# A change to a kernel

A Trainium2 kernel in raw Bass. Each change is traced through the code before it is run; then its result is given, and at the end why.

## The inputs

The reference program's inputs, by name, type and shape:

~~~text
x: float32 [8, 128, 128]
ctx_1024: float32 [8, 128, 128]
L0_attn_wq: float32 [1024, 128]
L0_attn_wk: float32 [1024, 128]
L0_attn_wv: float32 [1024, 128]
L0_attn_wo: float32 [128, 1024]
L0_xattn_Wq: float32 [128, 128]
L0_xattn_bq: float32 [128]
L0_xattn_Wk: float32 [128, 128]
L0_xattn_bk: float32 [128]
L0_xattn_Wv: float32 [128, 128]
L0_xattn_bv: float32 [128]
L0_ffn_Wg: float32 [128, 8]
L0_ffn_bg: float32 [8]
L0_ffn_We: float32 [128, 128]
L0_ffn_be: float32 [128]
L1_attn_W_attn: float32 [128, 384]
L1_attn_b_attn: float32 [384]
L1_attn_W_proj: float32 [128, 128]
L1_attn_b_proj: float32 [128]
L1_xattn_Wq: float32 [128, 128]
L1_xattn_Wk: float32 [128, 128]
L1_xattn_Wv: float32 [128, 128]
L1_ffn_w_gate: float32 [512, 128]
L1_ffn_w_up: float32 [512, 128]
L1_ffn_w_down: float32 [128, 512]
~~~

## The kernel

This version passes the check below. Parts that the changes do not touch are left out, as marked.

~~~python
from contextlib import ExitStack
import concourse.bass as bass
from concourse import mybir
ALU = mybir.AluOpType
ACT = mybir.ActivationFunctionType
F32 = mybir.dt.float32
F32R = mybir.dt.float32r
F16 = mybir.dt.float16
BF16 = mybir.dt.bfloat16
I32 = mybir.dt.int32
AX_X = mybir.AxisListType.X
P = 128
NB = 8
NTOK = NB * P
H = 16
DH0 = 64
G = 8
DH1 = 8
INNER = 512
NE = 8
NPAIR = NB // 2
TP = 2 * P
HP = 2 * H
# ... lines 24 to 29 stand in the diff
B0 = (0, 3, 6, 0, 4)
LAST = tuple(b + n - 1 for b, n in zip(B0, N))
MIDS, LATES = (0, 1, 2), (3, 4)
GROUP = tuple(g for g in MIDS for _ in range(N[g]))
NQ = NPAIR * QP
AHEAD = 5
TICKS0 = NQ + 3
T1 = NQ
SCALE0 = DH0 ** -0.5
SCALE1 = DH1 ** -0.5
SCALEX = P ** -0.5
EPS = 1e-5
MAGIC = 1.5 * 2.0 ** 23
MASKED = -1e30
EDGE = 32
# ... lines 45 to 51 stand in the diff
    with ExitStack() as ctx:
        def sb(name, shape, dt=F32):
            return ctx.enter_context(nc.sbuf_tensor(name, shape, dt))
        def sem(name):
            return ctx.enter_context(nc.semaphore(name))
# ... lines 57 to 68 left out
        V = sb("V", [P, 2, HP, VW])
        PT = sb("PT", [P, SLOTS_PT, 512])
        On = sb("On", [P, HP, DH0])
        OT = sb("OT", [P, 2, G, P])
        En = sb("En", [P, H, P], F16)
        rowmax = sb("rowmax", [P, P])
        MR = sb("MR", [P, 2, P], F16)
        ident = sb("ident", [P, P])
        ident_b = sb("ident_b", [P, P], BF16)
        maskq = sb("maskq", [P, P], BF16)
        maskk = sb("maskk", [P, P], BF16)
# ... lines 80 to 86 left out
        rec = sb("rec", [P, 2, H])
# ... lines 88 to 98 left out
        rot_s = sb("rot_s", [P, 4, P])
        decay_s = sb("decay_s", [P, P])
        wgu_s = sb("wgu_s", [P, 2 * INNER])
        wdn_s = sb("wdn_s", [P, INNER])
# ... lines 103 to 108 stand in the diff
        def part(i, n=4096):
            return arena[:, i * n:(i + 1) * n]
        def flat(x):
            return x.rearrange("p a b -> p (a b)")
# ... lines 113 to 126 stand in the diff
        kph, kpl, qph, qpl = (VNh[:, i * NTOK:(i + 1) * NTOK] for i in range(4))
        def two(first, offset, n, where=af):
            return dict(zip(LATES, (where[:, x + first:x + first + n] for x in (0, offset))))
        def ring(both):
# ... lines 131 to 134 left out
        kx1, vx1, x5r = (dict(zip(LATES, (af[:, i * 512:(i + 1) * 512], OTf[:, i * 512:(i + 1) * 512])))
# ... lines 136 to 138 left out
        hi, hT = (ring(two(8192 + i * 1024, 12288, 1024, ab)) for i in range(2))
# ... lines 140 to 142 left out
        def down_bank(b):
            return (4, 5, 2, 3)[b - B0[-1]] if b >= B0[-1] else 5
        def late_of(b):
            return LATES[b >= B0[-1]]
        def half(x, h):
            return x[:, h * TP:(h + 1) * TP]
        def pair(h):
            return slice(B0[-1] + 2 * h, B0[-1] + 2 * h + 2)
        wob = flat(wo[:]).bitcast(BF16)
        wgu_i, wdn_i = wob[:, 0:2 * INNER], wob[:, 2 * INNER:3 * INNER]
        def head(buf, n):
            return buf[:, n * P:(n + 1) * P]
        def by_column(buf, i):
            v = buf.rearrange("p (n a g t) -> p a g n t", a=2, g=G, t=8)
            return v[:, :, 2 * (i % 4):2 * (i % 4) + 2, :, :]
        def bank(i):
            return PS[:, i, :]
        named = {}
        def s(name):
# ... lines 162 to 168 stand in the diff
        PJ = ((0, 1, 2), (3, 4), (5, 6), (7, 8), (9,), (10,), (11,), ())
        def next_projection(t, k):
            banks = PJ[t % QP]
            return ((t // QP + 1, banks[k]),) if t < NQ - QP and k < len(banks) else ()
        def quad_bank(Q):
            return 3 if Q in (1, 3) else 2
        def z_max(b):
            return 4 * b - 3 if b else 0
# ... lines 177 to 188 left out
        def plan(kind, g, places):
            for place in places.split():
                at, i = place.split(":")
                t, k = at.split(".")
# ... lines 193 to 204 left out
        TAIL = (("scores", 0), ("whole", 2), ("ln", 1), ("rot", 0), ("norm", 1), ("decay", 0), ("product", 3),
                ("turn", 1), ("sum", 0), ("add", 0), ("rot", 1), ("q", 1), ("norm", 2), ("decay", 1), ("quant", 0),
# ... lines 207 to 217 left out
        for u in range(TICKS1):
            for uses, at in ((q_use, 0), (k_use, 5)):
                for b in range(NB):
                    if 0 <= u - at - u1(b) < 4:
                        uses[b, u - at - u1(b)] = len(q_use) + len(k_use)
# ... lines 223 to 233 left out
        def _(sp):
            sp.dma_start(xT[:, 0:TP], x_T[:, 0:TP]).then_inc(s("ld_x"), 16)
            for name, i, w in (("ld_wk", 0, wk0), ("ld_wq", 1, wq0), ("ld_wv", 2, wv0)):
                if i == 2:
                    sp.dma_start(xT[:, TP:NTOK], x_T[:, TP:NTOK]).then_inc(s("ld_x_rest"), 16)
# ... lines 239 to 244 stand in the diff
                sp.dma_start(wgu_s[:], wgu).then_inc(s("ld_late"), 16)
                sp.dma_start(wdn_s[:], wdn).then_inc(s("ld_late"), 16)
            def load_rest():
                sp.dma_start(cT[:], ctx_T).then_inc(s("ld_ctx"), 16)
                for dst, src in ((wx0[:, 0, :], xwq0), (wx0[:, 1, :], xwk0), (wx0[:, 2, :], xwv0),
# ... lines 250 to 252 left out
                                 (rot_s[:], rot)):
                    sp.dma_start(dst, src).then_inc(s("ld_ctx"), 16)
                for dst, src in ((bvx0[:], xbv0.partition_broadcast(P)), (wge_s[:], wge),
                                 (bge_s[:], bge.partition_broadcast(P)),
                                 (w1[:, 0:2, :], wqk1), (w1[:, 2, :], wv1), (b1[:], bqk1),
                                 (bv1_s[:], bv1.partition_broadcast(P)), (wp1_s[:], wp1),
                                 (bp1_s[:], bp1.partition_broadcast(P)), (decay_s[:], decay)):
                    sp.dma_start(dst, src).then_inc(s("ld_mid"), 16)
# ... lines 261 to 269 stand in the diff
                    load_rest()
                for h in range(2):
                    sp.wait_ge(*((pj_free[1], 6 * (p - 1) + 5 + h) if p else (s("vn_in"), 2 * h + 2)))
                    sp.dma_start(v_piece[2 * p + h].rearrange("n (t c) d -> (n t) (c d)", t=8), v_half(h))\
                        .then_inc(s(f"v_out{h}"), 16)
                for h in range(2):
                    sp.wait_ge(s(f"v_out{h}"), 16 * (p + 1))
                    if p >= 2:
                        sp.wait_ge(s("pv_done"), QP * (p - 1))
                    for t in range(8):
# ... lines 280 to 285 stand in the diff
                for i, x in enumerate((Kst[h], Qst[h])):
                    sp.dma_start(x[EDGE:P].rearrange("p n t -> p (n t)"), later[i, :, 0:H * N[h] * P])\
                        .then_inc(s(f"stack_in{h}"), 16)
                for hi_or_lo, slot, src in (("kp_hi", 0, kph), ("kp_lo", 1, kpl)):
                    sp.wait_ge(s(hi_or_lo), h + 1)
                    sp.dma_start(k_piece[h][slot], src[:, cols]).then_inc(s("k_out"), 16)
                for hi_or_lo, slot, src in (("qp_hi", 0, qph), ("qp_hi", 2, qph), ("qp_lo", 1, qpl)):
                    sp.wait_ge(s(hi_or_lo), h + 1)
                    sp.dma_start(q_piece[h][slot], src[:, cols]).then_inc(s("q_out"), 16)
                sp.wait_ge(s("k_out"), 32 * (h + 1))
                for r in range(2):
                    sp.dma_start(rows(Kst[h], r), k_piece[h].rearrange("i (d n) t -> (i d) (n t)", d=DH1))\
                        .then_inc(s(f"stack_in{h}"), 16)
                sp.wait_ge(s("q_out"), 48 * (h + 1))
                for r in range(2):
                    sp.dma_start(rows(Qst[h], r), q_piece[h][r:r + 2].rearrange("i (d n) t -> (i d) (n t)", d=DH1))\
                        .then_inc(s(f"stack_in{h}"), 16)
            for b in (n for what, n in TAIL if what in ("end3", "end")):
                if b < B0[-1]:
                    sp.wait_ge(*normalised(3, 2, b))
                else:
                    sp.wait_ge(s("x_end"), b - B0[-1] + 1)
                sp.dma_start(out[b], xt[:, b, :]).then_inc(s("out_sem"), 16)
            sp.wait_ge(s("out_sem"), 16 * NB)
        def tok(x, n=4):
            return x[:, 0:n * P].rearrange("p (b d) -> p b d", b=n)
        def tokens(x, g):
            return x[:, B0[g] * P:(B0[g] + N[g]) * P]
        def batches(x, g):
            return x[:, B0[g]:B0[g] + N[g]]
# ... lines 316 to 318 left out
        def _(pool):
            step = [0]
            ts, tt = nc.gpsimd.tensor_scalar, nc.gpsimd.tensor_tensor
            def link(ins):
                step[0] += 1
                ins.then_inc(s("pool_step"), 1)
# ... lines 325 to 364 stand in the diff
                ts(batches(shift, g), batches(mv, g)[:, :, 0], -1.0, None, ALU.mult)
                link(ts(v, batches(mv, g)[:, :, 1], EPS, None, ALU.add))
                link(tt(r, v, mhalf[:, 0:N[g]], ALU.pow))
                tt(batches(shift, g), batches(shift, g), r, ALU.mult)\
                    .then_inc(s(f"rstd{g}"), 1)
            def add_bias(g, k, bias, event):
                pool.wait_ge(s(f"xn{g}"), N[g] * (k + 1))
                tt(tok(tokens(tB, g), N[g]), batches(xt, g), bias.unsqueeze(1).broadcast_to([P, N[g], P]), ALU.add)\
                    .then_inc(s(event), 1)
            def ternary(n):
                src, dst = ((wgu_s[:, 0:INNER], wgu_i[:, 0:INNER]),
                            (wgu_s[:, INNER:2 * INNER], wgu_i[:, INNER:2 * INNER]), (wdn_s[:], wdn_i[:]))[n]
                link(ts(src, src, wscl[:, 4 + n:5 + n], MAGIC, ALU.mult, ALU.add))
                link(ts(src, src, MAGIC + 1.0, MAGIC - 1.0, ALU.min, ALU.max))
                ts(dst, src, MAGIC, None, ALU.subtract).then_inc(s("w_int"), 1)
            def mid(g, i):
# ... lines 381 to 386 left out
                if i == 4 and g == 2:
                    pool.wait_ge(s("w_scale"), 1)
                    pool.wait_ge(s("turn_done"), 8 * NPAIR)
# ... lines 390 to 410 left out
            def hidden_out(b):
                pool.wait_ge(s("h_scale"), b + 1)
                ts(sm8[:, 6, b:b + 1], hs[:, 2 * (late_of(b) - 3) + b % 2, 1:2], wscl[:, 2:3], None, ALU.mult)\
                    .then_inc(s("h_out"), 1)
            def tail(what, n):
# ... lines 416 to 422 left out
                    hidden_out(n)
                if what == "plus" and n >= B0[-1]:
                    root(n + 1, slice(n, n + 1))
# ... lines 426 to 432 stand in the diff
        def _(pe):
            mm, turn = nc.tensor.matmul, nc.tensor.transpose
            def tiles(g, dst, lhsT, rhs, shared=False):
                for b in range(N[g]):
                    c = slice(b * P, (b + 1) * P)
                    m = mm(dst[:, c], lhsT[:, c], rhs if shared else rhs[:, c], start=True, stop=True)
                return m
            def project(p, i):
                w, slot = i // 4, i % 2
                at = projected_at(p, i)
                if p == 0:
# ... lines 444 to 446 left out
                    if i >= 8:
                        pe.wait_ge(s("qk_lo"), i - 3)
                elif p > 1 or i >= 2:
                    pe.wait_ge(pj_free[slot], 6 * (p - 1) + i // 2)
                elif i == 0:
                    pe.wait_ge(s("lo_pool"), 5)
                if i >= 8:
                    h, cols = (i - 8) // 2, slice((i % 2) * 512, (i % 2) * 512 + 512)
                    x = slice(p * TP + h * P, p * TP + (h + 1) * P)
                    mm(bank(at), xh[:, x], w0l[:, 2, cols], start=True, stop=False)
                    mm(bank(at), xl[:, x], w0h[:, 2, cols], start=False, stop=False)
                    mm(bank(at), xh[:, x], w0h[:, 2, cols], start=False, stop=True).then_inc(s("proj_done"), 1)
                    return
                for gi in range(2):
                    g = slice((2 * (i % 4) + gi) * P, (2 * (i % 4) + gi + 1) * P)
                    dst = bank(at)[:, gi * TP:(gi + 1) * TP]
                    x = slice(p * TP, (p + 1) * TP)
                    mm(dst, w0l[:, w, g], xh[:, x], start=True, stop=False)
                    mm(dst, w0h[:, w, g], xl[:, x], start=False, stop=False)
                    m = mm(dst, w0h[:, w, g], xh[:, x], start=False, stop=True)
                m.then_inc(s("proj_done"), 1)
# ... lines 468 to 494 stand in the diff
                pe.wait_ge(s("exp_done"), Q + 1)
                pe.wait_ge(*v_there(p, q))
# ... lines 497 to 503 stand in the diff
                            first, n = (2 * j + a) * VW, 2 * j + h
                            m = mm(bank(4)[h * 64:h * 64 + 64, first:first + VN_COLS],
                                   PT[:, Q % SLOTS_PT, n * P + a * 64:n * P + a * 64 + 64],
                                   V[:, p % 2, 4 * q + n, 0:VN_COLS], start=True, stop=True)
                m.then_inc(s("pv_done"), 1)
            def turn_max(b):
                z = z_max(b)
                if z:
                    pe.wait_ge(s("turn_free"), z)
# ... lines 513 to 515 left out
                turn(bank(5)[0:H, 0:P], rowmax[:, b * H:(b + 1) * H], ident[:]).then_inc(s("turn_done"), 1)
            def turn_out(o):
                pe.wait_ge(s("turn_free"), z_out(o))
# ... lines 519 to 522 left out
                m.then_inc(s("turn_done"), 1)
            def project_out(b):
                pe.wait_ge(s("turn_free"), z_y(b))
                if b == 0:
                    pe.wait_ge(s("ld_wo"), 32)
                for g in range(G):
                    m = mm(bank(5)[:, 0:P], OT[:, b % 2, g, :], wo[:, g, :], start=(g == 0), stop=(g == G - 1))
                m.then_inc(s("turn_done"), 1)
# ... lines 531 to 533 left out
            def turn_x(g, k, at):
                for b in range(N[g]):
                    pe.wait_ge(*normalised(g, k, b))
                    m = turn(bank(at)[:, b * P:(b + 1) * P], xt[:, B0[g] + b, :], ident[:])
                m.then_inc(s(f"pe_x{g}"), 1)
                return
            def mid(g, i):
                if i == 0:
# ... lines 542 to 546 left out
                    mm(part_of(bank(6), g), wx0[:, 1, :], tokens(cT, g), start=True, stop=True).then_inc(s("pe_kx0"), 1)
# ... lines 548 to 551 left out
                if i == 4:
                    pe.wait_ge(s("vx0"), g + 1)
                    pe.wait_ge(s(f"xT{g}"), 1)
                    mm(part_of(bank(7), g), wx0[:, 0, :], tokens(xT, g), start=True, stop=True).then_inc(s("pe_q0"), 1)
# ... lines 556 to 568 left out
                if i == 13:
# ... lines 570 to 572 left out
                    for b in range(N[g]):
                        m = mm(bank(6 + b // 2)[:, (b % 2) * 256:(b % 2) * 256 + P + NE],
# ... lines 575 to 578 left out
                if i == 19:
                    pe.wait_ge(s(f"xT{g}"), 3)
                    mm(part_of(bank(7), g), w1[:, 1, :], tokens(xT, g), start=True, stop=True).then_inc(s("pe_k1a"), 1)
                if i == 20:
                    mm(part_of(bank(6), g), w1[:, 0, :], tokens(xT, g), start=True, stop=True).then_inc(s("pe_q1a"), 1)
                if i == 21:
                    pe.wait_ge(s("kp_lo"), g + 1)
                    tiles(g, part_of(bank(7), g), tokens(xT, g), w1[:, 2, :], True).then_inc(s("pe_v1a"), 1)
            def scores1(w, b, q, of_keys):
                if w >= 3:
# ... lines 589 to 594 stand in the diff
                    pe.wait_ge(s("mr1_done"), b + 1)
                t = slice((b - B0[g]) * P, (b - B0[g] + 1) * P)
                K, Q, dst = Kst[g], Qst[g], bank(w % 3)
                for h in range(4):
                    n, part_ = 4 * q + h, dst[:, h * P:(h + 1) * P]
                    if of_keys:
                        mm(part_, K[:, n, t], Q[:, n, t], start=(h == 0), stop=False)
                        mm(part_, En[:, n, :], MR[:, b % 2, :], start=False, stop=False)
                    else:
                        mm(part_, Q[:, n, t], K[:, n, t], start=(h == 0), stop=False)
                m = mm(dst.rearrange("p (h t) -> p h t", h=4)[:, :, 0:EDGE], ident_b[:],
                       (maskk if of_keys else maskq)[:, 0:EDGE].unsqueeze(1).broadcast_to([P, 4, EDGE]),
                       start=False, stop=True)
                m.then_inc(s("scores1_done"), 1)
            def weigh1(b, q):
                v, w = 4 * b + q, k_use[b, q]
                pe.wait_ge(s1_free[w % 3], w // 3 + 1)
                if q == 0:
                    pe.wait_ge(s("ve_done"), GROUP[b] + 1)
                    if b:
                        pe.wait_ge(s("o1_out"), b)
# ... lines 616 to 622 stand in the diff
                for b in range(NB):
                    if 0 <= u - u1(b) < 4:
                        scores1(q_use[b, u - u1(b)], b, u - u1(b), False)
                    if u - u1(b) == 4:
                        w = q_use[b, 3]
                        pe.wait_ge(s1_free[w % 3], w // 3 + 1)
                        for at, read in ((10, "on1_done"), (11, "onT1_done"), (12, "res1_done")):
                            outs = len([c for c in range(NB) if u1(c) + at < u])
                            if outs:
                                pe.wait_ge(s(read), outs)
                        if b:
                            pe.wait_ge(s("mr1_done"), b)
                        turn(bank(4)[0:H, 0:P], rowmax[:, b * H:(b + 1) * H], ident[:])\
                            .then_inc(s("pe_mt1"), 1)
# ... lines 637 to 639 left out
            def outputs(u):
# ... lines 641 to 643 left out
                for b in range(NB):
                    steps = out_step(b, u)
                    if steps:
                        pe.wait_ge(s("mr1_done"), len([c for c in range(NB) if u1(c) + 4 <= u]))
# ... lines 648 to 657 left out
                    if 2 in steps:
                        pe.wait_ge(s("onT1_done"), b + 1)
                        mm(bank(4)[:, P:2 * P], OnT1, wp1_s[:], start=True, stop=True).then_inc(s("pe_y1"), 1)
            def late(g, i):
                if i == 0:
                    pe.wait_ge(s("turn_free"), 8 * NPAIR)
# ... lines 664 to 666 left out
                    mm(part_of(bank(LBANKS[2]), g), wx1[:, 3, :], tokens(cT, g), start=True, stop=True).then_inc(s("pe_k1"), 1)
# ... lines 668 to 671 left out
                if i == 4:
# ... lines 673 to 675 left out
                    mm(part_of(bank(LBANKS[2]), g), wx1[:, 1, :], tokens(xT, g), start=True, stop=True).then_inc(s("pe_q"), 1)
# ... lines 677 to 707 left out
            def turn_hidden(b):
                g = late_of(b)
                pe.wait_ge(s("h_int"), b + 1)
                if b:
                    pe.wait_ge(s("res_f1"), min(b, B0[-1]))
# ... lines 713 to 723 left out
            def tail(what, n):
                g = LATES[-1]
                if what == "kv":
# ... lines 727 to 729 left out
                    mm(bank(LBANKS[2]), wx1[:, 3, :], tokens(cT, g), start=True, stop=True).then_inc(s("pe_k1"), 1)
                    tiles(g, bank(LBANKS[0]), tokens(cT, g), wx1[:, 4, :], True).then_inc(s("pe_vx1"), 1)
                if what == "turn":
# ... lines 733 to 736 left out
                    for b in range(2):
                        m = turn(bank(2 + n)[:, b * P:(b + 1) * P], xt[:, B0[g] + 2 * n + b, :], ident[:])
                    m.then_inc(s("pe_x4"), 1)
                if what == "q":
                    pe.wait_ge(s("x4T"), n + 1)
                    for w in range(2):
                        m = mm(half(bank(n), w), wx1[:, w, :], half(tokens(xT, g), n), start=True, stop=True)
                    m.then_inc(s("pe_q4"), 1)
                if what == "scores":
                    pe.wait_ge(s("k1_rot"), 2)
                    pe.wait_ge(s("q4_rot"), n + 1)
                    for b in range(2 * n, 2 * n + 2):
                        c = slice(b * P, (b + 1) * P)
                        m = mm(bank(2 + n)[:, (b % 2) * P:(b % 2 + 1) * P], kx1[g][:, c], lA[g][:, c], start=True, stop=True)
                    m.then_inc(s("pe_s4"), 1)
                if what == "sum":
                    pe.wait_ge(s("s4"), n + 1)
                    for b in range(2 * n, 2 * n + 2):
                        c = slice(b * P, (b + 1) * P)
                        m = mm(bank(n)[:, (b % 2) * P:(b % 2 + 1) * P], lD[g][:, c], vx1[g][:, c], start=True, stop=True)
# ... lines 757 to 771 left out
                    down(n)
            def run(t, k):
                for kind, g, i in TICKS.get((t, k), ()):
# ... lines 775 to 784 stand in the diff
                if t < NQ:
                    scores_k(t)
                if t % 4 == 3 and t < NQ - 1:
                    turn_max(t // 4 + 1)
# ... lines 789 to 795 stand in the diff
                if 1 <= t <= NQ:
                    weigh(t - 1)
                project_next(t, 2)
# ... lines 799 to 801 left out
                if t + AHEAD < NQ:
# ... lines 803 to 816 left out
        def _(act):
            fn = nc.scalar.activation
            def upper_weights(w):
                for j in range(2):
                    act.wait_ge(s(("ld_wk", "ld_wq", "ld_wv")[w] + str(j)), 16)
                    cols = slice(512 * j, 512 * j + 512)
# ... lines 823 to 827 left out
            def empty_projection(p, i):
                at = projected_at(p, i)
                src = bank(at).rearrange("p (g n t) -> p g n t", g=2, t=8)
                act.wait_ge(s("proj_done"), NPROJ * p + i + 1)
                if i < 8:
                    if p >= 2:
                        act.wait_ge(s("sk_done"), QP * (p - 1))
                    dst = by_column((KA, QS)[i // 4][p % 2][0:64, :], i)
                    for a in range(2):
                        m = fn(dst[:, a], src[a * 64:(a + 1) * 64], ACT.Copy)
                    m.then_inc(s("qk_hi"), 1)
                else:
# ... lines 840 to 842 left out
                    fn(v_half(h)[:, (i % 2) * 512:(i % 2) * 512 + 512], bank(at), ACT.Copy)\
                        .then_inc(s("vn_in") if p == 0 else pj_free[i % 2], 1)
            def exp0(Q):
                act.wait_ge(s("sk_done"), Q + 1)
                if Q >= SLOTS_PT:
                    act.wait_ge(s("pv_done"), Q - SLOTS_PT + 1)
                fn(PT[:, Q % SLOTS_PT, :], bank(3), ACT.Exp, scale=SCALE0).then_inc(s("exp_done"), 1)
            def place_out(o):
                b = o // 2
                act.wait_ge(s("turn_done"), z_out(o) + 1)
                src = bank(5).rearrange("p (m g t) -> p m g t", m=8, g=G)
                dst = OT[:, b % 2, :, :].rearrange("p g (m t) -> p m g t", t=8)
                if b >= 2 and o % 2 == 0:
                    act.wait_ge(s("turn_done"), z_y(b - 2) + 1)
                fn(dst[:, 8 * (o % 2):8 * (o % 2) + 8], src, ACT.Copy).then_inc(s("turn_free"), 1)
# ... lines 858 to 865 left out
            def copy_x(g, k, at):
                act.wait_ge(s(f"pe_x{g}"), k + 1)
                fn(tokens(xT, g), part_of(bank(at), g), ACT.Copy).then_inc(s(f"xT{g}"), 1)
# ... lines 869 to 997 left out
            for t in range(TICKS0):
                empty_next(t, 0)
                if t < NQ:
# ... lines 1001 to 1018 left out
        def _(dve):
            step = [0]
            V_ = nc.vector
            tt, ts, stt = V_.tensor_tensor, V_.tensor_scalar, V_.scalar_tensor_tensor
            def link(ins):
                step[0] += 1
                ins.then_inc(s("dve_step"), 1)
                dve.wait_ge(s("dve_step"), step[0])
            def over(x, n, width):
                return x.unsqueeze(1).broadcast_to([P, n, width])
            def across(x, n, width):
                return x.unsqueeze(2).broadcast_to([P, n, width])
            dve.wait_ge(s("hi"), 1)
            tt(xl[:, 0:TP], xT[:, 0:TP], xh[:, 0:TP].bitcast(F32), ALU.subtract).then_inc(s("lo"), 1)
            for j in range(2):
                cols = slice(512 * j, 512 * j + 512)
                dve.wait_ge(s("hi"), j + 2)
                tt(w0l[:, 0, cols], w0[:, 0, cols], w0h[:, 0, cols].bitcast(F32), ALU.subtract)\
                    .then_inc(s("lo"), 1)
# ... lines 1038 to 1044 stand in the diff
            def maxima(Q):
# ... lines 1046 to 1062 stand in the diff
                dve.wait_ge(s("pv_done"), Q + 1)
                if Q >= QP:
                    dve.wait_ge(s("turn_done"), z_out((Q - QP) // 2) + 1)
                link(V_.reciprocal(rec[:, Q % 2, 0:4], o[:, :, DH0]))
                tt(On[:, n:n + 4, :], o[:, :, 0:DH0], across(rec[:, Q % 2, 0:4], 4, DH0), ALU.mult)\
                    .then_inc(s("norm_done"), 1)
            def add_out(b):
                if b == 0:
                    dve.wait_ge(s("ld_wo"), 32)
                dve.wait_ge(s("turn_done"), z_y(b) + 1)
                tt(res[:, b, :], bank(5)[:, 0:P], xt[:, b, :], ALU.add).then_inc(s("turn_free"), 1)
# ... lines 1074 to 1077 left out
            def moments(g, k, *last):
                if last:
                    dve.wait_ge(*last)
                for b in range(B0[g], B0[g] + N[g]):
                    m = V_.bn_stats(stats[:, b, :], res[:, b, :])
                link(m)
                for b in range(B0[g], B0[g] + N[g]):
                    m = V_.bn_aggr(mv[:, b, :], stats[:, b, :])
                m.then_inc(s(f"moments{g}"), 1)
            def variance(bs):
                for b in range(bs.start, bs.stop):
                    m = V_.bn_stats(stats[:, b, :], res[:, b, :])
                link(m)
                for b in range(bs.start, bs.stop):
                    m = V_.bn_aggr(mv[:, b, :], stats[:, b, :])
                link(m)
                ts(nwt[:, 0, bs], mv[:, bs, 1], EPS, None, ALU.add).then_inc(s("variance"), 1)
            def centre(n, bs):
                dve.wait_ge(s("root"), n)
                for b in range(bs.start, bs.stop):
                    m = ts(xt[:, b, :], res[:, b, :], mv[:, b, 0:1], rstd[:, b:b + 1], ALU.subtract, ALU.mult)
                return m
            def mid(g, i):
                hb4 = slice(B0[g], B0[g] + N[g])
                if i == 0:
                    moments(g, 0, s("turn_free"), z_y(LAST[g]) + 1)
# ... lines 1104 to 1107 left out
                if i == 7:
                    dve.wait_ge(s("exp0"), g + 1)
                    link(V_.reduce_sum(sm8[:, 1, hb4], tok(part_of(mC, g), N[g]), AX_X))
                    link(V_.reciprocal(sm8[:, 2, hb4], sm8[:, 1, hb4]))
                if i == 8:
                    dve.wait_ge(s("x1b"), g + 1)
                    dve.wait_ge(s("pe_o0"), g + 1)
                    for j in range(N[g]):
                        b = B0[g] + j
                        m = stt(res[:, b, :], part_of(bank(6), g)[:, j * P:(j + 1) * P], sm8[:, 2, b:b + 1],
                                tB[:, b * P:(b + 1) * P], ALU.mult, ALU.add)
                    link(m)
                if i == 9:
                    moments(g, 1)
                if i == 13:
# ... lines 1123 to 1127 left out
                    link(tt(l4, ge[:, :, P:P + NE], over(bge_s[:, P:P + NE], N[g], NE), ALU.add))
                    link(V_.reduce_max(sm8[:, 0, hb4], l4, AX_X))
                    tt(l4, l4, across(sm8[:, 0, hb4], N[g], NE), ALU.subtract).then_inc(s("gate_sub"), 1)
                    tt(tok(part_of(mC, g), N[g]), ge[:, :, 0:P], over(bge_s[:, 0:P], N[g], P), ALU.add)
                if i == 15:
                    dve.wait_ge(s("gate_exp"), g + 1)
                    link(V_.reduce_sum(sm8[:, 1, hb4], batches(lgt, g), AX_X))
                    link(V_.reciprocal(sm8[:, 2, hb4], sm8[:, 1, hb4]))
                    for j in range(N[g]):
                        b = B0[g] + j
                        m = stt(res[:, b, :], mC[:, j * P:(j + 1) * P], sm8[:, 2, b:b + 1], xt[:, b, :],
                                ALU.mult, ALU.add)
                    link(m)
                    moments(g, 2)
                if i == 19:
                    dve.wait_ge(s("kp_hi"), g + 1)
                    stt(tokens(kpl, g), part_of(bank(7), g), b1[:, 1:2], tokens(kph, g), ALU.add, ALU.subtract)\
                        .then_inc(s("kp_lo"), 1)
                if i == 20:
                    dve.wait_ge(s("qp_hi"), g + 1)
# ... lines 1148 to 1154 stand in the diff
                       bv1_s[:].rearrange("p (n c) -> p n c", n=H).unsqueeze(1).broadcast_to([P, N[g], H, DH1]),
                       ALU.add).then_inc(s("ve_done"), 1)
            def scores(u):
                for b in range(NB):
                    if 0 <= u - u1(b) < 4:
                        q = u - u1(b)
                        w = q_use[b, q]
                        dve.wait_ge(s("scores1_done"), w + 1)
                        V_.reduce_max(rowmax[:, b * H + 4 * q:b * H + 4 * q + 4], tok(bank(w % 3)), AX_X)\
                            .then_inc(s1_free[w % 3], 1)
# ... lines 1165 to 1171 stand in the diff
                        o = bank(4).rearrange("p (n c) -> p n c", n=H)
                        dve.wait_ge(s("pe_ot1"), b + 1)
                        link(V_.reciprocal(rec[:, b % 2, :], o[:, :, DH1]))
                        if b:
                            dve.wait_ge(s("pe_on1"), b)
                        tt(On1.rearrange("p (n c) -> p n c", n=H), o[:, :, 0:DH1],
                           across(rec[:, b % 2, :], H, DH1), ALU.mult).then_inc(s("on1_done"), 1)
# ... lines 1179 to 1183 left out
            def hidden_product(b):
# ... lines 1185 to 1190 left out
                if g != LATES[-1]:
                    link(stt(h, silu, 1.0, bank(gate_bank(b)), ALU.add, ALU.mult))
                    silu = h
                stt(h, bank(gate_bank(b) + 1), sm8[:, 5, b:b + 1], silu, ALU.mult, ALU.mult)\
# ... lines 1195 to 1198 left out
                link(V_.tensor_reduce(sc[:, 0:1], h, AX_X, ALU.max, apply_absolute_value=True))
                link(ts(sc[:, 1:2], sc[:, 0:1], 1e-5, 1.0 / 127.0, ALU.max, ALU.mult))
                V_.reciprocal(sc[:, 2:3], sc[:, 1:2]).then_inc(s("h_scale"), 1)
            def hidden_whole(b):
# ... lines 1203 to 1207 left out
                ts(hi[g][:, b % 2, :], h, MAGIC + 127.0, MAGIC, ALU.min, ALU.subtract).then_inc(s("h_int"), 1)
            def add_down(b):
                dve.wait_ge(s("pe_down"), b + 1)
                dve.wait_ge(s("h_out"), b + 1)
                stt(res[:, b, :], bank(down_bank(b))[:, 0:P], sm8[:, 6, b:b + 1], xt[:, b, :],
                    ALU.mult, ALU.add).then_inc(s("res_f1"), 1)
            def rotate_keys(g):
                dve.wait_ge(s("pe_k1"), g - 2)
                tt(tok(lD[g]), tok(bank(LBANKS[1])), over(rot_s[:, 2, :], N[g], P), ALU.mult)
                tt(tok(lC[g]), tok(bank(LBANKS[2])), over(rot_s[:, 3, :], N[g], P), ALU.mult).then_inc(s("k1_mul"), 1)
# ... lines 1218 to 1238 left out
            def late(g, i):
# ... lines 1240 to 1242 left out
                if i == 4:
                    dve.wait_ge(s("pe_q"), g - 2)
                    tt(tok(lA[g]), tok(bank(LBANKS[1])), over(rot_s[:, 0, :], N[g], P), ALU.mult)
                    tt(tok(lE[g]), tok(bank(LBANKS[2])), over(rot_s[:, 1, :], N[g], P), ALU.mult).then_inc(s("q_mul"), 1)
                    dve.wait_ge(s("q_mul"), g - 2)
                    tt(lA[g], lA[g], lE[g], ALU.add).then_inc(s("q_rot"), 1)
                if i == 6:
                    dve.wait_ge(s("pe_sx1"), g - 2)
                    tt(tok(lD[g]), tok(bank(LBANKS[0])), over(decay_s[:], N[g], P), ALU.mult).then_inc(s("sx1"), 1)
# ... lines 1252 to 1265 left out
            def tail(what, n):
# ... lines 1267 to 1269 left out
                if what == "ln":
                    dve.wait_ge(s("res1_done"), B0[g] + 2 * n + 2)
# ... lines 1272 to 1293 left out
                if what == "end":
                    centre(n + 1, slice(n, n + 1)).then_inc(s("x_end"), 1)
# ... lines 1296 to 1316 left out
            for t in range(TICKS0):
# ... lines 1318 to 1337 left out
                if t + AHEAD < NQ:
# ... lines 1339 to 1351 left out
def kernel(**inputs):
    import numpy as np
    import concourse.bacc as bacc
    from concourse.bass_utils import run_bass_kernel_spmd
    f = {k: np.asarray(v) for k, v in inputs.items()}
    c = np.ascontiguousarray
    def by_group(w):
        return c(w.reshape(2, G, DH0, P).transpose(3, 1, 0, 2).reshape(P, 1024))
    swap = np.arange(P) ^ 1
    f32 = np.float32
    base = (np.arange(0, P, 2, dtype=f32) + f32(0.4 * P)) / f32(1.4 * P)
    pos = np.arange(P, dtype=f32)
    scale = base[None, :] ** (pos / f32(512.0))[:, None]
    freqs = f32(1.0) / f32(10000.0) ** (np.arange(P // 2, dtype=f32) / f32(P // 2))
    angle = pos[:, None] * freqs[None, :]
    sign = np.where(np.arange(P) % 2 == 0, -1.0, 1.0).astype(f32)
    def twice(t):
        return np.repeat(t, 2, axis=1).T.astype(f32)
    rot = np.stack([twice(np.cos(angle) * scale), twice(np.sin(angle) * scale) * sign[:, None],
                    twice(np.cos(angle) * (f32(1.0) / scale)),
                    twice(np.sin(angle) * (f32(1.0) / scale)) * sign[:, None]], axis=1)
    ahead = pos[None, :] - pos[:, None]
    decay = np.where(ahead >= 0, f32(0.96875) ** np.maximum(ahead, 0), 0).astype(f32)
# ... lines 1375 to 1380 stand in the diff
        "ctx_T": c(f["ctx_1024"].transpose(2, 0, 1).reshape(P, NTOK)),
        "wq0": by_group(f["L0_attn_wq"]), "wk0": by_group(f["L0_attn_wk"]), "wv0": c(f["L0_attn_wv"].T),
        "wo0": c(f["L0_attn_wo"].reshape(P, 2, G, DH0).transpose(1, 3, 2, 0).reshape(P, G, P)),
# ... lines 1384 to 1386 left out
        "wge": c(np.concatenate([f["L0_ffn_We"], f["L0_ffn_Wg"]], axis=1)),
        "bge": np.concatenate([f["L0_ffn_be"], f["L0_ffn_bg"]]).reshape(1, P + NE),
        "wqk1": c(wa[:, 0:2 * P].reshape(P, 2, H, DH1).transpose(0, 1, 3, 2).reshape(P, 2, P)),
        "bqk1": c(ba[0:2 * P].reshape(2, H, DH1).transpose(2, 1, 0).reshape(P, 2)),
        "wv1": c(wa[:, 2 * P:3 * P]), "bv1": c(ba[2 * P:3 * P].reshape(1, P)),
        "wp1": f["L1_attn_W_proj"], "bp1": f["L1_attn_b_proj"].reshape(1, P),
        "xwq1": f["L1_xattn_Wq"], "xwq1s": c(f["L1_xattn_Wq"][:, swap]),
# ... lines 1394 to 1400 stand in the diff
            for n, a in arrays.items()]
    result = nc.dram_tensor("out", (NB, P, P), F32, kind="ExternalOutput").ap()
    decoder(nc, *args, result)
    done = run_bass_kernel_spmd(nc, [arrays], core_ids=[0])
    return done.results[0]["out"]
~~~

## The check

Each version is built for the chip and then run in the instruction-level simulator with its race detector on. The run must end, and the outputs must be finite and agree with the reference within bounds. A version can fail by a data race, a semaphore race, a deadlock, NaN or inf, wrong values, a read of memory that it has not written, or a refusal by the build. The simulator fills memory that was never written with NaN and refuses most reads of bytes that still belong to an earlier tile.

## Change 1, to the kernel above

~~~diff
--- before.py
+++ after.py
@@ -24,6 +24,7 @@
 QP = HP // 4
 VW = 96
 VN_COLS = DH0 + 4
+VC = 16
 NPROJ = 12
 SLOTS_PT = 3
 N = (3, 3, 2, 4, 4)
@@ -45,7 +46,7 @@
 NW = INNER * P
 def decoder(nc, x_tok, x_T, ctx_T, wq0, wk0, wv0, wo0, xwq0, xbq0, xwk0, xbk0, xwv0, xbv0,
             wge, bge, wqk1, bqk1, wv1, bv1, wp1, bp1, xwq1, xwq1s, xwk1, xwk1s, xwv1,
-            wgu, wdn, rot, decay, later, out):
+            wgu, wdn, rot, decay, later, pick, out):
     v_piece = nc.dram_tensor("v_piece", [NB, H, P, DH0], F32, kind="Internal").ap()
     k_piece = [nc.dram_tensor(f"k_piece{g}", [2, P, N[g] * P], F16, kind="Internal").ap() for g in MIDS]
     q_piece = [nc.dram_tensor(f"q_piece{g}", [3, P, N[g] * P], F16, kind="Internal").ap() for g in MIDS]
@@ -103,6 +104,7 @@
         wabs = sb("wabs", [P, 4])
         wscl = sb("wscl", [P, 8])
         ones = sb("ones", [P, P])
+        still = sb("still", [P, 1])
         hs = sb("hs", [P, 4, 4])
         sm8 = sb("sm8", [P, 8, NB])
         lgt = sb("lgt", [P, NB, NE])
@@ -113,14 +115,14 @@
         KA = [part(0), part(3)]
         KB = [part(1), part(4)]
         QS = [part(2), part(5)]
+        QM = [part(12, 2048), part(13, 2048)]
         w0f, Vf, af = flat(w0[:]), V[:].rearrange("p a n c -> p (a n c)"), arena[:].bitcast(F32)
         ab = arena[:].bitcast(BF16)
         tB = w0f[:, 0:NTOK]
         mA, mC, kx0, vx0 = (w0f[:, NTOK + i * 512:NTOK + (i + 1) * 512] for i in range(4))
         stacks = [arena[:, 0:12288], arena[:, 12288:24576], Vf[:, 0:4096].bitcast(F16)]
         Kst, Qst = ([st.rearrange("p (i n t) -> p i n t", i=2, n=H)[:, i] for st in stacks] for i in range(2))
-        VE = [af[:, 12288 + B0[g] * H * 32:12288 + (B0[g] + N[g]) * H * 32]
-              for g in MIDS]
+        VE = [af[:, 14336 + B0[g] * H * VC:14336 + (B0[g] + N[g]) * H * VC] for g in MIDS]
         o1 = Vf[:, 4096:5120].rearrange("p (i c) -> p i c", i=2)
         On1, OnT1 = Vf[:, 5120:5120 + P], Vf[:, 5120 + P:5120 + 2 * P]
         VNh = VN[:].bitcast(F16)
@@ -162,7 +164,8 @@
             if name not in named:
                 named[name] = sem(name)
             return named[name]
-        qk_in = [sem("qk_in0"), sem("qk_in1")]
+        k_in = [sem("k_in0"), sem("k_in1")]
+        q_in = [sem("q_in0"), sem("q_in1")]
         pj_free = [sem("pj_free0"), sem("pj_free1")]
         s1_free = [sem(f"s1_free{i}") for i in range(3)]
         block = ctx.enter_context(nc.Block())
@@ -239,6 +242,14 @@
                 for j in range(2):
                     cols = slice(j * 512, (j + 1) * 512)
                     sp.dma_start(w0[:, i, cols], w[:, cols]).then_inc(s(name + str(j)), 16)
+            def load_pick(b):
+                sp.dma_start(KA[b][64:P, :], pick).then_inc(k_in[b], 16)
+            load_pick(0)
+            def copy_queries(b):
+                if b >= 2:
+                    sp.wait_ge(s("sk_done"), 4 * (b - 1))
+                sp.dma_start(QM[b % 2][0:64, :], QS[b // 2 % 2][0:64, b % 2 * 2048:(b % 2 + 1) * 2048])\
+                    .then_inc(q_in[b % 2], 16)
             def load_first():
                 sp.dma_start(wo[:], wo0).then_inc(s("ld_wo"), 16)
                 sp.dma_start(xt[:], x_tok).then_inc(s("ld_wo"), 16)
@@ -261,9 +272,9 @@
             for p in range(NPAIR):
                 b = p % 2
                 sp.wait_ge(s("qk_hi"), 8 * p + 4)
-                sp.dma_start(KB[b][64:P, :], KA[b][0:64, :]).then_inc(qk_in[b], 16)
-                sp.wait_ge(*((pj_free[1], 6 * (p - 1) + 2) if p else (s("qk_lo"), 4)))
-                sp.dma_start(KB[b][0:64, :], KA[b][64:P, :]).then_inc(qk_in[b], 16)
+                sp.dma_start(KB[b][64:P, :], KA[b][0:64, :]).then_inc(k_in[b], 16)
+                sp.wait_ge(s("qk_hi"), 8 * p + 8)
+                copy_queries(2 * p)
                 if p == 1:
                     load_first()
                 if p == 2:
@@ -280,6 +291,9 @@
                         sp.dma_start(V[t::8, b, h * H:(h + 1) * H, 0:DH0],
                                      v_piece[2 * p + h].rearrange("n (t c) d -> t c n d", t=8)[t])\
                             .then_inc(s(f"v_load{b}{h}"), 16)
+                copy_queries(2 * p + 1)
+                if p == 0:
+                    load_pick(1)
             for h in MIDS:
                 cols = slice(B0[h] * P, (B0[h] + N[h]) * P)
                 sp.wait_ge(*((s("sk_done"), 24), (s("sk_done"), NQ), (s("pv_done"), NQ))[h])
@@ -325,40 +339,30 @@
                 pool.wait_ge(s("pool_step"), step[0])
             pool.memset(ident[:], 0.0)
             pool.memset(mhalf[:], -0.5)
+            pool.memset(MR[:], 0.0)
             link(pool.memset(ident_b[:], 0.0))
             for m in (ident, ident_b):
                 m = pool.affine_select(out=m[:], in_=m[:], compare_op=ALU.not_equal, fill=1.0,
                                        base=0, pattern=[[-1, P]], channel_multiplier=1)
-            m.then_inc(s("ident_set"), 1)
+            m.then_inc(s("made"), 1)
             link(pool.memset(V[:, :, :, DH0:VW], 0.0))
-            pool.memset(V[:, :, :, DH0:DH0 + 1], 1.0).then_inc(s("v_ones"), 1)
+            pool.memset(V[:, :, :, DH0:DH0 + 1], 1.0).then_inc(s("made"), 1)
             for w in range(1, 3):
                 for j in range(2):
                     cols = slice(512 * j, 512 * j + 512)
                     pool.wait_ge(s("hi"), 2 * w + j + 2)
                     tt(w0l[:, w, cols], w0[:, w, cols], w0h[:, w, cols].bitcast(F32), ALU.subtract)\
                         .then_inc(s("lo_pool"), 1)
-            pool.memset(En[:], 0.0)
-            link(pool.memset(MR[:], 0.0))
-            link(pool.affine_select(out=En[:], in_=En[:], compare_op=ALU.not_equal, fill=1.0,
-                                    base=0, pattern=[[-1, H], [0, P]], channel_multiplier=1))
-            pool.affine_select(out=En[:], in_=En[:], compare_op=ALU.not_equal, fill=1.0,
-                               base=-32, pattern=[[-1, H], [0, P]], channel_multiplier=1)\
-                .then_inc(s("setup"), 1)
             pool.wait_ge(s("hi"), 8)
             tt(xl[:, TP:NTOK], xT[:, TP:NTOK], xh[:, TP:NTOK].bitcast(F32), ALU.subtract).then_inc(s("lo_pool"), 1)
-            pool.memset(maskq[:], 0.0)
-            pool.memset(maskk[:], 0.0)
-            link(pool.memset(ones[:], 1.0))
-            pool.affine_select(out=maskq[:], in_=maskq[:], compare_op=ALU.is_ge, fill=MASKED,
-                               base=0, pattern=[[-1, P]], channel_multiplier=1)
-            pool.affine_select(out=maskk[:], in_=maskk[:], compare_op=ALU.is_ge, fill=MASKED,
-                               base=0, pattern=[[1, P]], channel_multiplier=-1)\
-                .then_inc(s("masks"), 1)
-            link(pool.memset(af[:, 12288:16384], 0.0))
-            for v in VE:
-                m = pool.memset(v.rearrange("p (x c) -> p x c", c=32)[:, :, DH1:DH1 + 1], 1.0)
-            m.then_inc(s("ve_ones"), 1)
+            def spread(b):
+                link(pool.memset(still[:], 0.0))
+                pool.wait_ge(s("turn_free"), z_max(b) + 1)
+                for q in range(4):
+                    to = QM[b % 2][64:P, 512 * q:512 * (q + 1)].rearrange("p (n t) -> p n t", n=4)
+                    pool.tensor_copy(to, MR[64:P, b % 2, :].unsqueeze(1).broadcast_to([64, 4, P]))\
+                        .then_inc(s("spread"), 1)
+                pool.wait_ge(s("spread"), 4 * (b + 1))
             def rsqrt(g, k):
                 v, r = nwt[:, 0, B0[g]:B0[g] + N[g]], batches(rstd, g)
                 pool.wait_ge(s(f"moments{g}"), k + 1)
@@ -426,7 +430,27 @@
             def run(t, k):
                 for kind, g, i in TICKS.get((t, k), ()):
                     {"mid": mid, "late": late, "tail": tail}[kind](g, i)
+            spread(0)
+            pool.memset(maskq[:], 0.0)
+            pool.memset(maskk[:], 0.0)
+            link(pool.memset(ones[:], 1.0))
+            pool.affine_select(out=maskq[:], in_=maskq[:], compare_op=ALU.is_ge, fill=MASKED,
+                               base=0, pattern=[[-1, P]], channel_multiplier=1)
+            pool.affine_select(out=maskk[:], in_=maskk[:], compare_op=ALU.is_ge, fill=MASKED,
+                               base=0, pattern=[[1, P]], channel_multiplier=-1)
+            link(pool.memset(En[:], 0.0))
+            link(pool.affine_select(out=En[:], in_=En[:], compare_op=ALU.not_equal, fill=1.0,
+                                    base=0, pattern=[[-1, H], [0, P]], channel_multiplier=1))
+            pool.affine_select(out=En[:], in_=En[:], compare_op=ALU.not_equal, fill=1.0,
+                               base=-32, pattern=[[-1, H], [0, P]], channel_multiplier=1)\
+                .then_inc(s("made"), 1)
+            link(pool.memset(af[:, 14336:16384], 0.0))
+            for v in VE:
+                m = pool.memset(v.rearrange("p (x c) -> p x c", c=VC)[:, :, DH1:DH1 + 1], 1.0)
+            m.then_inc(s("made"), 1)
             for t in range(T1 + TICKS1):
+                if t % 4 == 3 and t < NQ - 1:
+                    spread(t // 4 + 1)
                 for k in range(3):
                     run(t, k)
         @block.tensor
@@ -468,27 +492,28 @@
             def scores_q(Q):
                 p, q = Q // QP, Q % QP
                 if q == 0:
-                    pe.wait_ge(qk_in[p % 2], 32 * (p // 2 + 1))
+                    pe.wait_ge(k_in[p % 2], 16 * (p // 2 + 2))
                     pe.wait_ge(*((pj_free[1], 6 * (p - 1) + 4) if p else (s("qk_lo"), 8)))
                 if Q >= 2:
                     pe.wait_ge(s("max_done"), Q if Q > AHEAD - 1 else Q - 1)
                 for h in range(4):
                     n, dst = 4 * q + h, bank(quad_bank(Q))[:, h * P:(h + 1) * P]
                     mm(dst, head(QS[p % 2], n), head(KB[p % 2], n), start=True, stop=False)
-                    m = mm(dst, head(QS[p % 2], n), head(KA[p % 2], n), start=False, stop=True)
+                    m = mm(dst, head(QS[p % 2][0:64], n), head(KA[p % 2][0:64], n), start=False, stop=True)
                 m.then_inc(s("sq_done"), 1)
             def scores_k(Q):
-                p, q, b = Q // QP, Q % QP, Q // 4
+                p, q = Q // QP, Q % QP
                 if Q:
                     pe.wait_ge(s("exp_done"), Q)
                 else:
                     pe.wait_ge(s("max_done"), 4)
-                pe.wait_ge(s("turn_free"), z_max(b) + 1)
+                if Q % 4 == 0:
+                    pe.wait_ge(q_in[Q // 4 % 2], 16 * (Q // 8 + 1))
+                pe.wait_ge(s("spread"), Q + 1)
                 for h in range(4):
                     n, dst = 4 * q + h, bank(3)[:, h * P:(h + 1) * P]
                     mm(dst, head(KB[p % 2], n), head(QS[p % 2], n), start=True, stop=False)
-                    mm(dst, head(KA[p % 2], n), head(QS[p % 2], n), start=False, stop=False)
-                    m = mm(dst, En[:, n % H, :], MR[:, b % 2, :], start=False, stop=True)
+                    m = mm(dst, head(KA[p % 2], n), head(QM[Q // 4 % 2], n % H), start=False, stop=True)
                 m.then_inc(s("sk_done"), 1)
             def weigh(Q):
                 p, q = Q // QP, Q % QP
@@ -497,7 +522,7 @@
                 if Q:
                     pe.wait_ge(s("norm_done"), Q)
                 else:
-                    pe.wait_ge(s("v_ones"), 1)
+                    pe.wait_ge(s("made"), 2)
                 for j in range(2):
                     for a in range(2):
                         for h in range(2):
@@ -589,6 +614,7 @@
                     pe.wait_ge(s1_free[w % 3], w // 3)
                 else:
                     pe.wait_ge(s("max_done"), NQ)
+                    pe.wait_ge(s("made"), 3)
                 g = GROUP[b]
                 pe.wait_ge(s(f"stack_in{g}"), 96)
                 if of_keys:
@@ -616,7 +642,7 @@
                 for r in range(4):
                     g = GROUP[b]
                     n = (b - B0[g]) * H + 4 * q + r
-                    m = mm(bank(3)[32 * r:32 * r + 32, q * P:(q + 1) * P], VE[g][:, 32 * n:32 * n + 32],
+                    m = mm(bank(3)[32 * r:32 * r + VC, q * P:(q + 1) * P], VE[g][:, VC * n:VC * (n + 1)],
                            PT[:, v % SLOTS_PT, r * P:(r + 1) * P], start=True, stop=True)
                 m.then_inc(s("pv1_done"), 1)
             def scores(u):
@@ -775,10 +801,9 @@
                     {"mid": mid, "late": late, "tail": tail}[kind](g, i)
             for i in range(NPROJ):
                 project(0, i)
-            pe.wait_ge(s("ident_set"), 1)
+            pe.wait_ge(s("made"), 1)
             for Q in range(AHEAD):
                 scores_q(Q)
-            pe.wait_ge(s("setup"), 1)
             turn_max(0)
             for t in range(TICKS0):
                 project_next(t, 0)
@@ -789,7 +814,7 @@
                 project_next(t, 1)
                 if t == 12:
                     pe.wait_ge(s("w_abs"), 1)
-                    pe.wait_ge(s("masks"), 1)
+                    pe.wait_ge(s("made"), 3)
                     mm(bank(6)[:, 0:3], ones[:], wabs[:, 0:3], start=True, stop=True)\
                         .then_inc(s("pe_wsum"), 1)
                 run(t, 0)
@@ -1038,7 +1063,8 @@
             def lower_parts(p, i):
                 src = bank(projected_at(p, i)).rearrange("p (g n t) -> p g n t", g=2, t=8)
                 dve.wait_ge(s("qk_hi"), 8 * p + i + 1)
-                upper, lower = (by_column((KA, QS)[i // 4][p % 2][x, :], i) for x in (slice(0, 64), slice(64, P)))
+                upper = by_column((KA, QS)[i // 4][p % 2][0:64, :], i)
+                lower = by_column((KB[p % 2][0:64, :], QS[p % 2][64:P, :])[i // 4], i)
                 for a in range(2):
                     m = tt(lower[:, a], src[a * 64:(a + 1) * 64], upper[:, a], ALU.subtract)
                 m.then_inc(s("qk_lo") if p == 0 else pj_free[i % 2], 1)
@@ -1046,17 +1072,18 @@
                 dve.wait_ge(s("sq_done"), Q + 1)
                 V_.reduce_max(rowmax[:, 4 * Q:4 * Q + 4], tok(bank(quad_bank(Q))), AX_X)\
                     .then_inc(s("max_done"), 1)
-            def negated_maxima(event, count, src, b, done):
+            def negated_maxima(event, count, src, b, done, at):
                 dve.wait_ge(s(event), count)
-                link(ts(MR[0:H, b % 2, :], src[0:H, 0:P], -1.0, None, ALU.mult))
-                stt(MR[32:32 + H, b % 2, :], src[0:H, 0:P], -1.0, MR[0:H, b % 2, :],
+                upper, lower = (MR[r:r + H, b % 2, :] for r in (at, at + 32))
+                link(ts(upper, src[0:H, 0:P], -1.0, None, ALU.mult))
+                stt(lower, src[0:H, 0:P], -1.0, upper,
                     ALU.mult, ALU.subtract).then_inc(s(done), 1)
             def max_rows(b):
                 if b == 0:
-                    dve.wait_ge(s("setup"), 1)
+                    dve.wait_ge(s("made"), 1)
                 if b >= 2:
-                    dve.wait_ge(s("sk_done"), 4 * (b - 1))
-                negated_maxima("turn_done", z_max(b) + 1, bank(5), b, "turn_free")
+                    dve.wait_ge(s("spread"), 4 * (b - 1))
+                negated_maxima("turn_done", z_max(b) + 1, bank(5), b, "turn_free", 64)
             def normalize(Q):
                 n = 4 * (Q % QP)
                 o = bank(4)[:, 0:4 * VW].rearrange("p (n d) -> p n d", n=4)
@@ -1148,7 +1175,7 @@
                     stt(tokens(qpl, g), part_of(bank(6), g), b1[:, 0:1], tokens(qph, g), ALU.add, ALU.subtract)\
                         .then_inc(s("qp_lo"), 1)
                 if i == 21:
-                    dve.wait_ge(s("ve_ones"), 1)
+                    dve.wait_ge(s("made"), 4)
                     dve.wait_ge(s("pe_v1a"), g + 1)
                     tt(VE[g].rearrange("p (b n c) -> p b n c", b=N[g], n=H)[:, :, :, 0:DH1],
                        part_of(bank(7), g).rearrange("p (b n c) -> p b n c", b=N[g], n=H),
@@ -1165,7 +1192,7 @@
                     if u - u1(b) == 4:
                         if b >= 2:
                             dve.wait_ge(s("scores1_done"), k_use[b - 2, 3] + 1)
-                        negated_maxima("pe_mt1", b + 1, bank(4), b, "mr1_done")
+                        negated_maxima("pe_mt1", b + 1, bank(4), b, "mr1_done", 0)
             def outputs(u):
                 for b in range(NB):
                     if 0 in out_step(b, u):
@@ -1375,6 +1402,7 @@
     key = np.arange(EDGE, P)[:, None]
     later = np.tile(np.stack([np.where(pos[None, :] == key, 60000.0, 0.0),
                               np.where(pos[None, :] < key, -60000.0, 0.0)]), (1, 1, H * max(N[0:3]))).astype(np.float16)
+    pick = np.tile(np.repeat(np.eye(32, H, dtype=np.float16), P, axis=1), (2, 2))
     wa, ba = f["L1_attn_W_attn"], f["L1_attn_b_attn"]
     arrays = {
         "x_tok": c(f["x"].transpose(1, 0, 2)), "x_T": c(f["x"].transpose(2, 0, 1).reshape(P, NTOK)),
@@ -1394,7 +1422,7 @@
         "xwk1": f["L1_xattn_Wk"], "xwk1s": c(f["L1_xattn_Wk"][:, swap]), "xwv1": f["L1_xattn_Wv"],
         "wgu": c(np.concatenate([f["L1_ffn_w_gate"].T, f["L1_ffn_w_up"].T], axis=1)),
         "wdn": c(f["L1_ffn_w_down"].T.reshape(4, P, P).transpose(1, 0, 2).reshape(P, INNER)),
-        "rot": c(rot), "decay": decay, "later": later,
+        "rot": c(rot), "decay": decay, "later": later, "pick": c(pick),
     }
     nc = bacc.Bacc("TRN2", target_bir_lowering=False, num_devices=1)
     args = [nc.dram_tensor(n, a.shape, mybir.dt.from_np(a.dtype), kind="ExternalInput").ap()
~~~

### Trace

1. Hunks in order.
 - `VC = 16` is added, and the signature gains `pick`.
 - `still` [P, 1] is added.
 - `QM` takes arena parts 12 and 13 of 2048 F16; `VE` moves to af 14336 with stride `VC`.
 - `qk_in` becomes `k_in` and `q_in`.
 - SP gains `load_pick` and `copy_queries`, loses the KA-low to KB copy, and gains a wait on `qk_hi` 8p+8.
 - Pool moves the setup of En, masks and VE, adds `spread`, and merges five events into `made`.
 - PE gets new waits and operands in `scores_q` and `scores_k`; `weigh` waits on `made`; `scores1` waits for `made` 3; `weigh1` writes 16 rows.
 - DVE writes K's low part straight to KB, and MR rows by `at`.
 - The host builds `pick`.

2. Arena bounds. QM[0] is F16 24576..26624 and QM[1] is 26624..28672, which is F32 12288..14336. VE needs 8·16·16 = 2048 F32, 14336..16384. The removed code used 12288..16384, so the arena holds both; stacks 0 and 1 end at F16 24576. The old early memset of this range shows it is free then. `still` is four bytes per partition. No overlap.

3. Does the algebra survive? QS is [qhi; qlo] and KB is [klo; khi], so their product is qhi·klo + qlo·khi. `QS[0:64]` with `KA[0:64]` adds qhi·khi. Only qlo·klo is dropped, about 2^-22 relative, and in both orientations. For keys, KA with QM gives khi·qhi plus `pick` times the MR rows. `np.eye(32, H)` repeated 128 times is (32, 2048), tiled to (64, 4096): row 64+r is 1 where n%16 == r, and row 96+r likewise. MR holds the upper part at 64..79 and the lower at 96..111. Head 17 picks rows 65 and 97, and QM column block 17%16 = 1. This matches. `pick` follows `later` in both the dict and the signature.

4. Who writes KA[64:P] and KB before `scores_q`? `k_in[p % 2]` must reach 16·(p//2+2): p=0 gives 32 = pick + KB; p=1 gives 32; p=2 and p=3 give 48. Each target is the full total issued by then, so partial increments of two DMAs in flight cannot meet it. KB[0:64] is written by DVE, whose `qk_lo` 8 or `pj_free[1]` 6(p-1)+4 follows i=7. Reuse at p=2: ACT waits `sk_done` 8 before `qk_hi`, and both the DVE write and the KB DMA follow `qk_hi`. PE matmuls complete in program order by the Trainium skill's TensorE page, so `sk_done` 8 also covers the earlier `scores_q`. Closed.

5. QM[0:64]. `copy_queries(b)` for b=2 waits `sk_done` 4, the last reader of QM[0]; b=7 waits 24, batch 5's last reader. The source waits `qk_hi` 8p+8. `scores_k(4b)` waits `q_in` 16·(b//2+1): 16 for b=1, 64 for b=7. Copy b+2 cannot start before b is consumed, so one DMA per semaphore is in flight. QS overwrite for pair p+2 follows `sk_done` 8(p+1), after both copies. Closed.

6. `QM` has a second writer, Pool, in QM[64:P]. Does `spread(b)` overwrite rows PE still reads? It waits `turn_free` z_max(b)+1. That comes from `max_rows(b)`, after `turn_done` of `turn_max(b)`, issued at tick 4b-1 after `scores_k(4b-1)`. In-order completion on PE puts batches b-2 and b-1 behind it. b=0 waits 1, b=1 waits 2, b=7 waits 26. The DMA touches other partitions.

7. MR. `max_rows(b)` for b≥2 waits `spread` 4(b-1), so batch b-2's four copies are done. For b=2 that is 4. The initial zeroing precedes `link(pool.memset(ident_b...))` and `made` 1, for which DVE waits. Rows 80..95 and 112..127 stay zero. The upper row write is linked before `stt` reads it; `stt` has one PSUM and one SBUF tensor. In layer 1 rows 0 and 32 are used, En is zero on 64 and up, and stale rows there are finite. Each `spread` increment follows one 4-head copy and `scores_k(Q)` waits Q+1, matching its own quad. The copy reads and writes SBUF only, which GpSimd may do.

8. Could the new program orders deadlock? SP at p=1 issues KB, then waits `sk_done` 4 (tick 3). Of SP, `scores_q(8)` at tick 3 waits only for the KB and pick DMAs, issued earlier. At p=2, KB follows `copy_queries(3)`, which waits `sk_done` 8, tick 7; `scores_q(16)` is at tick 11. `copy_queries(4)` waits `sk_done` 12 at tick 11, needed at tick 16. Copy 7 waits 24, needed at tick 28. `load_first` follows `sk_done` 4, ahead of PE's `w_abs` wait at tick 12. Pool's `spread(b)` at tick 4b-1 needs PE and DVE only up to that tick; PE needs it at 4b. The plan's exact places are left out, but the printed orders contain no backward need.

9. Merged `made`. Only Pool increments it, in order: ident 1, V ones 2, masks and En 3, VE 4. Waits: 1 before `scores_q` and `max_rows`, 2 in `weigh(0)`, 3 at tick 12 and in early `scores1`, 4 at i == 21. En's chain is linked at each step, and mask selects precede those links. `made` 3 comes after `spread(0)`, which needs `max_rows(0)` and `turn_max(0)`, neither waiting on anything past `made` 1 in the printed lines. No cycle.

10. `weigh1` writes `bank(3)[32r:32r+16]`. Who wrote rows 16..31 of each quadrant, if the unprinted copy takes all? `scores_k` filled all 128 rows and 512 columns of bank 3 with finite scores in layer 0. A later identity transpose keeps other columns clear of that junk, and DVE reads columns 0..8 of each 32 in bank 4. VE's unused columns 9..15 are zeroed. Output starts 0, 32, 64, 96 are legal. The accumulation starts with `start=True`.

11. New operands: K=64 matmuls start at partition 0 on both sides; the DVE output shifting to partition 0 has one PSUM input. No builder limit is met on the printed lines.

12. Nothing found fails. The riskiest access is Pool's write of QM[64:P] against PE's reads two batches back, closed by `pool.wait_ge(s("turn_free"), z_max(b) + 1)`. Remaining risk is in left-out lines, such as an old event name. The forecast is a pass.

Verdict before the run: it passes the check (chance of passing: 81 in 100).

### Result

The version passed the check. It also gave the right result on a Trainium2 chip.

## Why change 1 passed

A near version failed with a data race:

~~~text
RaceCondition: Serialization hazard (Pool instruction with Q7 core 4 reading SBUF partitions 64-79 then Pool instruction with Q7 core 0 reading SBUF partitions 64-79): the earlier instruction is Pool instruction #18 and engine Pool is only synchronized with Pool instructions through #17 when the current instruction issues; two Q7 cores both reading, or both writing, the same 16 SBUF partitions at the same time can corrupt data and hang the Pool engine (seen on trn2 hardware). Make the Pool engine wait for the earlier instruction's completion before it issues the current one.
Earlier instruction:
[cut]
~~~

From that version to this one:

~~~diff
--- before.py
+++ after.py
@@ -105,4 +105,5 @@
         wscl = sb("wscl", [P, 8])
         ones = sb("ones", [P, P])
+        still = sb("still", [P, 1])
         hs = sb("hs", [P, 4, 4])
         sm8 = sb("sm8", [P, 8, NB])
@@ -356,4 +357,5 @@
             tt(xl[:, TP:NTOK], xT[:, TP:NTOK], xh[:, TP:NTOK].bitcast(F32), ALU.subtract).then_inc(s("lo_pool"), 1)
             def spread(b):
+                link(pool.memset(still[:], 0.0))
                 pool.wait_ge(s("turn_free"), z_max(b) + 1)
                 for q in range(4):
@@ -361,4 +363,5 @@
                     pool.tensor_copy(to, MR[64:P, b % 2, :].unsqueeze(1).broadcast_to([64, 4, P]))\
                         .then_inc(s("spread"), 1)
+                pool.wait_ge(s("spread"), 4 * (b + 1))
             def rsqrt(g, k):
                 v, r = nwt[:, 0, B0[g]:B0[g] + N[g]], batches(rstd, g)
~~~

The place most easily broken is `spread`. Its `pool.tensor_copy(to, MR[64:P, b % 2, :]...)` starts at partition 64, so its Q7 cores are counted from there: core 0 takes partitions 64-79. A Pool instruction that starts at partition 0 gives those partitions to core 4. Issued back to back with no wait, the two can be on the same 16 partitions at once. The message states this rule, and the Trainium skill's GPSIMD page warns that consecutive Pool instructions are no barrier between cores.

Two lines hold it off. `link(pool.memset(still[:], 0.0))` ends in `pool.wait_ge(s("pool_step"), step[0])`. By the strict FIFO that the skill states for each Q7 core, its completion on all eight cores means that earlier full-width work is finished before the copies issue. `pool.wait_ge(s("spread"), 4 * (b + 1))` counts all four copies before the next Pool instruction issues; for b=0 it is 4, for b=7 it is 32.

The near version lacks `still`, this link and that last wait. Its message has core 4 reading partitions 64-79, then core 0 reading them, with Pool synchronized only through #17 and not #18. That order is full-width first and copy second, so the leading `link` is the line that prevents it. The instruction names are cut; #18 is likely the `tt` into `xl`, which only increments `lo_pool` before `spread(0)`.

The trace in hindsight. The forecast was right, but no step reached the deciding risk. Step 7 took the copies as settled with "The copy reads and writes SBUF only, which GpSimd may do", and never asked which Q7 cores serve a start at partition 64, or why `still` and the closing `spread` wait exist. Step 12 named QM against PE as riskiest; that wait is real, but the near version failed elsewhere.

Step 8's "needed at tick 16" for `copy_queries(4)` holds, since `scores_k(16)` runs at tick 16; no false number was found there. Step 10's "identity transpose" and unprinted copy, and step 8's plan places, rest on left-out lines. The result settles those doubts for the simulator and for one right chip run.

To carry over. When a Pool instruction starts at a partition other than 0, check that a completion wait or an explicit drain stands between it and the Pool instructions before and after it in which other Q7 cores also read, or also write, the same 16 partitions.
